# A change to a kernel

A Trainium2 kernel in Tile for eight cores. Each change is traced through the code before it is run; then its result is given, and at the end why.

## The inputs

From the reference program:

~~~python
kernel_name = 'mk_flamingo_gated_d1_seqx_r4_3bbf6c'
~~~

The reference program's inputs, by name, type and shape, before any split over the cores:

~~~text
x: bfloat16 [16, 256, 256]
ctx_1024: bfloat16 [16, 256, 256]
g_xattn: bfloat16 [1]
g_ffn: bfloat16 [1]
L0_xattn_Wq: bfloat16 [256, 256]
L0_xattn_bq: bfloat16 [256]
L0_xattn_Wk: bfloat16 [256, 256]
L0_xattn_bk: bfloat16 [256]
L0_xattn_Wv: bfloat16 [256, 256]
L0_xattn_bv: bfloat16 [256]
L0_xattn_Wo: bfloat16 [256, 256]
L0_xattn_bo: bfloat16 [256]
L0_ffn_w_router: bfloat16 [256, 8]
L0_ffn_w1: bfloat16 [8, 256, 512]
L0_ffn_w3: bfloat16 [8, 256, 512]
L0_ffn_w2: bfloat16 [8, 512, 256]
L0_ffn_ws1: bfloat16 [256, 512]
L0_ffn_ws3: bfloat16 [256, 512]
L0_ffn_ws2: bfloat16 [512, 256]
~~~

## The kernel

This version passes the check below.

~~~python
from concourse import mybir
import concourse.bass as bass
dt = mybir.dt
AF = mybir.ActivationFunctionType
ALU = mybir.AluOpType
AX = mybir.AxisListType
BF, F32 = dt.bfloat16, dt.float32
CAP = 128.0
UNSAFE_SQ = (4.0 * 60.0) ** 2
def input_shard_spec():
    ax = ("core_a", "core_b", "hbm")
    return {"x": (ax, None, None), "ctx_1024": (ax, None, None)}
def kernel(tc, ins, outs):
    nc = tc.nc
    x, ctx, out = ins["x"], ins["ctx_1024"], outs[0]
    w = {k[3:]: v for k, v in ins.items() if k.startswith("L0_")}
    with (
        tc.sbuf_pool(name="cst", bufs=1) as C,
        tc.sbuf_pool(name="wk", bufs=3) as W,
        tc.psum_pool(name="ps2", bufs=2) as P2,
        tc.psum_pool(name="ps3", bufs=3) as P3,
        tc.psum_pool(name="ps1", bufs=1) as P1,
    ):
        ones = C.tile([128, 128], BF, name="ones")
        nc.vector.memset(ones[:], 1.0)
        zrow = C.tile([128, 512], BF, name="zrow")
        nc.vector.memset(zrow[:], 0.0)
        ident = C.tile([128, 128], BF, name="ident")
        nc.gpsimd.affine_select(out=ident[:], in_=ones[:], compare_op=ALU.is_equal, fill=0.0, base=0,
                                pattern=[[-1, 128]], channel_multiplier=1)
        mhalf = C.tile([128, 2], F32, name="mhalf")
        nc.vector.memset(mhalf[:], -0.5)
        wn = {nm: C.tile([128, 2, 256], BF, name=nm + "_n") for nm in ("Wk", "Wq", "Wv", "Wo")}
        x_sb = C.tile([128, 2, 2, 256], BF, name="x_sb")
        c_sb = C.tile([128, 2, 2, 256], BF, name="c_sb")
        def ldw(eng, nm):
            eng.dma_start(out=wn[nm][:], in_=w["xattn_" + nm][:, :].rearrange("(t p) d -> p t d", p=128))
        def ldc(eng, b):
            eng.dma_start(out=c_sb[:, b], in_=ctx[b].rearrange("(t p) d -> p t d", p=128))
        def ldx(eng, g):
            eng.dma_start(out=x_sb[:, g], in_=x[:, g * 128:(g + 1) * 128, :].rearrange("b p d -> p b d"))
        bqr = C.tile([1, 256], BF, name="bqr")
        bvb = C.tile([128, 256], BF, name="bvb")
        bob = C.tile([128, 256], BF, name="bob")
        gx = C.tile([128, 2], BF, name="gx")
        wr = C.tile([128, 2, 8], BF, name="wr")
        ldx(nc.sync, 0)
        ldc(nc.scalar, 0)
        ldw(nc.sync, "Wk")
        ldw(nc.scalar, "Wq")
        warm = C.tile([128, 2], F32, name="warm")
        nc.scalar.activation(warm[:], mhalf[:], AF.Exp)
        nc.sync.dma_start(out=bqr[:], in_=w["xattn_bq"][None, :])
        ldw(nc.sync, "Wv")
        nc.sync.dma_start(out=bvb[:], in_=w["xattn_bv"][None, :].to_broadcast([128, 256]))
        ldc(nc.sync, 1)
        ldx(nc.sync, 1)
        nc.sync.dma_start(out=gx[:, 0:1], in_=ins["g_xattn"][None, :].to_broadcast([128, 1]))
        nc.sync.dma_start(out=gx[:, 1:2], in_=ins["g_ffn"][None, :].to_broadcast([128, 1]))
        ldw(nc.sync, "Wo")
        nc.sync.dma_start(out=bob[:], in_=w["xattn_bo"][None, :].to_broadcast([128, 256]))
        nc.sync.dma_start(out=wr[:], in_=w["ffn_w_router"][:, :].rearrange("(k p) e -> p k e", p=128))
        ws1 = C.tile([128, 2, 512], BF, name="ws1")
        ws3 = C.tile([128, 2, 512], BF, name="ws3")
        ws2 = C.tile([128, 4, 256], BF, name="ws2")
        nc.sync.dma_start(out=ws1[:], in_=w["ffn_ws1"][:, :].rearrange("(k p) h -> p k h", p=128))
        nc.sync.dma_start(out=ws3[:], in_=w["ffn_ws3"][:, :].rearrange("(k p) h -> p k h", p=128))
        nc.sync.dma_start(out=ws2[:], in_=w["ffn_ws2"][:, :].rearrange("(k p) d -> p k d", p=128))
        w1 = C.tile([128, 8, 2, 512], BF, name="w1")
        w3 = C.tile([128, 8, 2, 512], BF, name="w3")
        w2 = C.tile([128, 8, 4, 256], BF, name="w2")
        for e in range(8):
            nc.sync.dma_start(out=w1[:, e], in_=w["ffn_w1"][e].rearrange("(k p) h -> p k h", p=128))
            nc.sync.dma_start(out=w3[:, e], in_=w["ffn_w3"][e].rearrange("(k p) h -> p k h", p=128))
            nc.sync.dma_start(out=w2[:, e], in_=w["ffn_w2"][e].rearrange("(k p) d -> p k d", p=128))
        pm = P1.tile([128, 512], F32, name="pm", tag="o")
        def warm_pe(n, cols=512):
            for _ in range(n):
                nc.tensor.matmul(pm[:, 0:cols], ones[:], zrow[:, 0:cols], start=True, stop=True)
        warm_pe(6)
        V = C.tile([128, 2, 2, 16, 17], BF, name="V")
        nc.gpsimd.memset(V[:, :, :, :, 16:17], 1.0)
        hb = C.tile([128, 8], BF, name="hb")
        with nc.allow_low_precision("sums of zeros and a single one"):
            nc.vector.tensor_reduce(hb[:], ident[:].rearrange("p (j d) -> p j d", d=16), axis=AX.X, op=ALU.add)
        mcol = C.tile([128, 2], F32, name="mcol")
        nc.vector.tensor_reduce(mcol[:], hb[:].rearrange("p (i r) -> p r i", r=2), axis=AX.X, op=ALU.add)
        ltri = C.tile([128, 128], BF, name="ltri")
        nc.gpsimd.affine_select(out=ltri[:], in_=ones[:], compare_op=ALU.is_gt, fill=0.0, base=0,
                                pattern=[[1, 128]], channel_multiplier=-1)
        iota1 = C.tile([128, 128], BF, name="iota1")
        nc.gpsimd.iota(iota1[:], pattern=[[1, 128]], base=1, channel_multiplier=0, allow_small_or_imprecise_dtypes=True)
        bcol = C.tile([128, 2], F32, name="bcol")
        tg = C.tile([128, 2], F32, name="tg")
        def tr(dst, src):
            nc.tensor.transpose(dst, src, ident[:])
        def copy(eng, dst, src):
            if eng == "a":
                nc.scalar.copy(dst, src)
            else:
                nc.vector.tensor_copy(dst, src)
        def wT(nm, eng, scale=None, P=P3, tag="m"):
            t = C.tile([128, 2, 256], BF, name=nm + "_T")
            pt = P.tile([128, 2, 2, 128], BF, name="pt", tag=tag)
            for k in range(2):
                for r in range(2):
                    tr(pt[:, k, r, :], wn[nm][:, r, k * 128:(k + 1) * 128])
            if scale is not None:
                nc.vector.tensor_scalar(t[:], pt[:].rearrange("p k r f -> p k (r f)"), scale, None, ALU.mult)
            else:
                copy(eng, t[:], pt[:].rearrange("p k r f -> p k (r f)"))
            return t
        def transT(srcs, dst, eng):
            pt = P3.tile([128, 2, 2, 128], BF, name="pt", tag="m")
            for i, s in enumerate(srcs):
                for k in range(2):
                    tr(pt[:, k, i, :], s[:, k * 128:(k + 1) * 128])
            copy(eng, dst, pt[:].rearrange("p k r f -> p k (r f)"))
        def layernorm(src, dst, eng=None):
            n = src.shape[1]
            st = W.tile([128, n, 6], F32, name="st", tag="st")
            mv = W.tile([128, n, 2], F32, name="mv", tag="mv")
            for i in range(n):
                nc.vector.bn_stats(st[:, i, :], src[:, i, :])
                nc.vector.bn_aggr(mv[:, i, :], st[:, i, :])
            ve = W.tile([128, n], F32, name="ve", tag="ve")
            nc.vector.tensor_scalar(ve[:], mv[:, :, 1], 1e-5, None, ALU.add)
            rs = W.tile([128, n], F32, name="rs", tag="rs")
            nc.gpsimd.tensor_tensor(rs[:], ve[:], mhalf[:, 0:n], ALU.pow)
            for i in range(n):
                (eng or nc.vector).tensor_scalar(dst[:, i, :], src[:, i, :], mv[:, i, 0:1], rs[:, i:i + 1], ALU.subtract, ALU.mult)
        kT = C.tile([128, 2, 2, 256], BF, name="kT")
        qr = C.tile([128, 2, 2, 256], BF, name="qr")
        qT = C.tile([128, 2, 2, 2, 2, 128], BF, name="qT")
        xn = C.tile([128, 2, 2, 256], BF, name="xn")
        cT = C.tile([128, 2, 2, 256], BF, name="cT")
        xnT = C.tile([128, 2, 2, 256], BF, name="xnT")
        def kproj(b, h, eng):
            pp = P3.tile([128, 256], F32, name="pp", tag="m")
            for k in range(2):
                nc.tensor.matmul(pp[:], wkT[:, k, h * 128:(h + 1) * 128], cT[:, b, k, :], start=k == 0, stop=k == 1)
            copy(eng, kT[:, b, h], pp[:])
        def vproj(b):
            pp = P3.tile([128, 2, 256], F32, name="pp", tag="m")
            for t in range(2):
                for k in range(2):
                    nc.tensor.matmul(pp[:, t, :], cT[:, b, k, t * 128:(t + 1) * 128], wvT[:, k, :], start=k == 0, stop=k == 1)
            for t in range(2):
                nc.vector.tensor_tensor(V[:, b, t, :, 0:16], pp[:, t].rearrange("p (h d) -> p h d", d=16),
                                        bvb[:].rearrange("p (h d) -> p h d", d=16), ALU.add)
        def xtrans(g, bs, eng):
            n = len(bs)
            pt = P3.tile([128, 2, n * 128], BF, name="pt", tag="m")
            for i, b in enumerate(bs):
                for k in range(2):
                    tr(pt[:, k, i * 128:(i + 1) * 128], xn[:, g, b, k * 128:(k + 1) * 128])
            copy(eng, xnT[:, g, :, bs[0] * 128:(bs[0] + n) * 128], pt[:])
        def qproj(g, bs, h, eng):
            n = len(bs) * 128
            cols = slice(bs[0] * 128, bs[0] * 128 + n)
            pp = P3.tile([128, n], F32, name="pp", tag="m")
            for k in range(2):
                nc.tensor.matmul(pp[:], wqT[:, k, h * 128:(h + 1) * 128], xnT[:, g, k, cols], start=k == 0, stop=k == 1)
            if eng == "a":
                nc.scalar.activation(qr[:, g, h, cols], pp[:], AF.Identity, bias=bcol[:, h:h + 1])
            else:
                nc.vector.tensor_scalar(qr[:, g, h, cols], pp[:], bcol[:, h:h + 1], None, ALU.add)
            for par in range(2):
                nc.vector.tensor_scalar(qT[:, g, par, h].rearrange("p b t -> p (b t)")[:, cols], qr[:, g, h, cols],
                                        mcol[:, par:par + 1], None, ALU.mult)
        x2 = C.tile([128, 2, 2, 256], F32, name="x2")
        xb = C.tile([128, 2, 2, 256], F32, name="xb")
        xn2 = C.tile([128, 2, 2, 256], BF, name="xn2")
        xn2T = C.tile([128, 2, 2, 256], BF, name="xn2T")
        pos, pTs = {}, {}
        def S(j):
            g, b, h, ip = j // 8, (j // 4) % 2, (j // 2) % 2, 2 * (j % 2)
            ps = P2.tile([128, 2, 2, 2, 128], F32, name="ps", tag="s")
            for kc in range(2):
                for i in range(2):
                    r = 32 * (ip + i)
                    nc.tensor.matmul(ps[:, i, kc], kT[r:r + 32, b, h, kc * 128:(kc + 1) * 128],
                                     qT[r:r + 32, g, :, h, b, :], start=True, stop=True)
            pT = W.tile([128, 2, 2, 2, 128], BF, name="pT", tag="pT", bufs=4)
            nc.scalar.activation(pT[:], ps[:], AF.Exp, scale=0.25)
            pTs[j] = pT
        def PV(j):
            b, h, ip = (j // 4) % 2, (j // 2) % 2, 2 * (j % 2)
            if j % 4 == 0:
                pos[j // 4] = P1.tile([128, 16, 17], F32, name="po", tag="o")
            po, pT = pos[j // 4], pTs[j]
            for i in range(2):
                for par in range(2):
                    hd = h * 8 + 2 * (ip + i) + par
                    for kc in range(2):
                        nc.tensor.matmul(po[:, hd, :], pT[:, i, kc, par, :], V[:, b, kc, hd, :], start=kc == 0, stop=kc == 1)
        ons, oTs = {}, {}
        def norm(u):
            po = pos[u]
            rec = W.tile([128, 16], F32, name="rec", tag="rec")
            nc.vector.reciprocal(rec[:], po[:, :, 16])
            on = W.tile([128, 256], BF, name="on", tag="on")
            nc.vector.tensor_tensor(on[:].rearrange("p (h d) -> p h d", d=16), po[:, :, 0:16],
                                    rec[:].unsqueeze(2).to_broadcast([128, 16, 16]), ALU.mult)
            ons[u] = on
        def post1a(u):
            g, b = u // 2, u % 2
            on = ons[u]
            pt = P3.tile([128, 256], BF, name="pt", tag="m")
            for k in range(2):
                tr(pt[:, k * 128:(k + 1) * 128], on[:, k * 128:(k + 1) * 128])
            oT = W.tile([128, 256], BF, name="oT", tag="oT")
            nc.vector.tensor_copy(oT[:], pt[:])
            oTs[u] = oT
        def post1b(u):
            g, b = u // 2, u % 2
            oT = oTs[u]
            pw = P3.tile([128, 256], F32, name="pw", tag="m")
            for k in range(2):
                nc.tensor.matmul(pw[:], oT[:, k * 128:(k + 1) * 128], woT[:, k, :], start=k == 0, stop=k == 1)
            nc.vector.tensor_tensor(x2[:, g, b, :], pw[:], xb[:, g, b, :], ALU.add)
            layernorm(x2[:, g, b:b + 1, :], xn2[:, g, b:b + 1, :])
        lgs = [C.tile([128, 2, 8], F32, name=f"lg{g}") for g in range(2)]
        def post2(u):
            g, b = u // 2, u % 2
            pt2 = P3.tile([128, 2, 128], BF, name="pt2", tag="m")
            for k in range(2):
                tr(pt2[:, k, :], xn2[:, g, b, k * 128:(k + 1) * 128])
            nc.vector.tensor_copy(xn2T[:, g, :, b * 128:(b + 1) * 128], pt2[:])
            pl = P3.tile([128, 8], F32, name="pl", tag="m")
            for k in range(2):
                nc.tensor.matmul(pl[:], xn2T[:, g, k, b * 128:(b + 1) * 128], wr[:, k, :], start=k == 0, stop=k == 1)
            nc.vector.tensor_copy(lgs[g][:, b, :], pl[:])
        M = C.tile([128, 2, 2, 8], BF, name="M")
        cwb = C.tile([128, 2, 2, 8], BF, name="cwb")
        rks = [C.tile([128, 2, 8], F32, name=f"rk{g}") for g in range(2)]
        cw2 = C.tile([128, 2, 2, 8], F32, name="cw2")
        csort = C.tile([128, 2, 8], F32, name="csort")
        ctop = C.tile([128, 2, 8], F32, name="ctop")
        code = C.tile([1, 2], dt.int32, name="code")
        codes = [None, None]
        frac8 = C.tile([128, 8], F32, name="frac8")
        nc.gpsimd.iota(frac8[:], pattern=[[1, 8]], base=0, channel_multiplier=0, allow_small_or_imprecise_dtypes=True)
        unsafe = C.tile([1, 1], F32, name="unsafe")
        def bounds():
            sqk = C.tile([128, 2, 2, 256], BF, name="sqk")
            sqq = C.tile([128, 2, 2, 256], BF, name="sqq")
            for b in range(2):
                nc.gpsimd.tensor_tensor(sqk[:, b], kT[:, b], kT[:, b], ALU.mult)
            for g in range(2):
                nc.gpsimd.tensor_tensor(sqq[:, g], qr[:, g], qr[:, g], ALU.mult)
            pb = P3.tile([128, 2, 8, 8], F32, name="pb", tag="m")
            for i, sq in enumerate((sqk, sqq)):
                for j in range(8):
                    nc.tensor.matmul(pb[:, i, j, :], sq[:, j // 4, (j // 2) % 2, (j % 2) * 128:(j % 2 + 1) * 128], hb[:], start=True, stop=True)
            mk = W.tile([128, 2], BF, name="mk", tag="mk")
            nc.vector.tensor_reduce(mk[:], pb[:].rearrange("p i j h -> p i (j h)"), axis=AX.X, op=ALU.max)
            pk = P3.tile([1, 2, 128], F32, name="pk", tag="m")
            for i in range(2):
                nc.tensor.matmul(pk[:, i, :], mk[:, i:i + 1], ident[:], start=True, stop=True)
            kk = W.tile([1, 2], F32, name="kk", tag="kk")
            nc.vector.tensor_reduce(kk[:], pk[:], axis=AX.X, op=ALU.max)
            nc.vector.tensor_scalar(unsafe[:], kk[:, 0:1], kk[:, 1:2], UNSAFE_SQ, ALU.mult, ALU.is_gt)
            nc.vector.tensor_scalar(unsafe[:], unsafe[:], 4.0, None, ALU.mult)
        def flags(g):
            pn = P3.tile([128, 8], F32, name="pn", tag="m")
            for b in range(2):
                nc.tensor.matmul(pn[:], ones[:], M[:, g, b, :], start=b == 0, stop=b == 1)
            nc.vector.scalar_tensor_tensor(csort[:, g], frac8[:], 1.0 / 16.0, pn[:], ALU.mult, ALU.add)
            cf = W.tile([1, 9], F32, name="cf", tag="cf")
            nc.vector.tensor_scalar(cf[:, 0:8], csort[0:1, g], CAP + 0.75, None, ALU.is_gt)
            nc.vector.tensor_copy(cf[:, 8:9], unsafe[:])
            cs = W.tile([1, 1], F32, name="cs", tag="cs")
            nc.vector.tensor_reduce(cs[:], cf[:], axis=AX.X, op=ALU.add)
            nc.vector.tensor_copy(code[:, g:g + 1], cs[:])
            codes[g] = nc.values_load(code[0:1, g:g + 1], min_val=0, max_val=12)
        def overflow(g, i):
            nc.vector.max(ctop[:, g], csort[:, g])
            sel = W.tile([128, 8], F32, name="sel", tag="sel")
            nc.vector.tensor_scalar(sel[:], csort[:, g], ctop[:, g, i:i + 1], None, ALU.is_equal)
            tmp = W.tile([128, 2, 8], F32, name="tmp", tag="tmp")
            ei = W.tile([128, 1], F32, name="ei", tag="ei")
            nc.vector.tensor_tensor(tmp[:, 0], sel[:], frac8[:], ALU.mult)
            nc.vector.tensor_reduce(ei[:], tmp[:, 0], axis=AX.X, op=ALU.add)
            eint = W.tile([1, 1], dt.int32, name="eint", tag="eint")
            nc.vector.tensor_copy(eint[:], ei[0:1, :])
            e = nc.tensor.value_load(eint[0:1, 0:1], min_val=0, max_val=7)
            rki = W.tile([128, 2], F32, name="rki", tag="rki")
            cwi = W.tile([128, 2], BF, name="cwi", tag="cwi")
            for src, dst in ((rks[g][:], rki), (cwb[:, g], cwi)):
                nc.vector.tensor_tensor(tmp[:], src, sel[:].unsqueeze(1).to_broadcast([128, 2, 8]), ALU.mult)
                with nc.allow_low_precision("one nonzero term"):
                    nc.vector.tensor_reduce(dst[:], tmp[:], axis=AX.X, op=ALU.add)
            G = W.tile([128, 2, 128], BF, name="Go", tag="Go", bufs=1)
            for t in range(2):
                nc.vector.tensor_scalar(G[:, t], iota1[:], CAP, rki[:, t:t + 1], ALU.add, ALU.is_equal)
            px = P3.tile([128, 2, 128], F32, name="pxo", tag="m")
            for k in range(2):
                for t in range(2):
                    nc.tensor.matmul(px[:, k], xn2[:, g, t, k * 128:(k + 1) * 128], G[:, t], start=t == 0, stop=t == 1)
            xo = W.tile([128, 2, 128], BF, name="xo", tag="xo", bufs=1)
            nc.vector.tensor_copy(xo[:], px[:])
            pc = P3.tile([128, 1], F32, name="pco", tag="m")
            for t in range(2):
                nc.tensor.matmul(pc[:], G[:, t], cwi[:, t:t + 1], start=t == 0, stop=t == 1)
            cs = W.tile([128, 1], F32, name="cso", tag="cso")
            nc.vector.tensor_scalar(cs[:], pc[:], tg3[:, 2:3], None, ALU.mult)
            pg = P3.tile([128, 2, 128], BF, name="pgo", tag="m")
            for t in range(2):
                tr(pg[:, t], G[:, t])
            gt = W.tile([128, 2, 128], BF, name="gto", tag="gto", bufs=1)
            nc.vector.tensor_copy(gt[:], pg[:])
            p = P2.tile([128, 2, 4, 128], F32, name="p", tag="s")
            for wi, wt in enumerate((w1, w3)):
                wf = wt[:].rearrange("p e k h -> p (e k h)")
                for c in range(4):
                    for k in range(2):
                        nc.tensor.matmul(p[:, wi, c], wf[:, bass.ds(e * 1024 + (k * 512 + c * 128), 128)], xo[:, k],
                                         start=k == 0, stop=k == 1)
            h = W.tile([128, 4, 128], BF, name="h", tag="h")
            act_mul(h[:], p[:, 0], p[:, 1], [128, 4, 128], False, None)
            py = P3.tile([128, 256], F32, name="py", tag="m")
            wf = w2[:].rearrange("p e c d -> p (e c d)")
            for c in range(4):
                nc.tensor.matmul(py[:], h[:, c], wf[:, bass.ds(e * 1024 + c * 256, 256)], start=c == 0, stop=c == 3)
            ys = W.tile([128, 256], BF, name="ys", tag="ys")
            nc.vector.tensor_scalar(ys[:], py[:], cs[:], None, ALU.mult)
            for t in range(2):
                nc.tensor.matmul(accs[g][:, t, :], gt[:, t], ys[:], start=False, stop=True, skip_group_check=True)
        def redo(g):
            for b in range(2):
                po = P3.tile([128, 16, 17], F32, name="po", tag="m")
                for hd in range(16):
                    h, i, par = hd // 8, (hd % 8) // 2, hd % 2
                    ps = P2.tile([128, 256], F32, name="psq", tag="s")
                    nc.tensor.matmul(ps[:], qT[32 * i:32 * i + 32, g, par, h, b, :], kT[32 * i:32 * i + 32, b, h, :], start=True, stop=True)
                    mx = W.tile([128, 1], F32, name="mx", tag="mx")
                    nc.vector.tensor_reduce(mx[:], ps[:], axis=AX.X, op=ALU.max)
                    nc.vector.tensor_scalar(mx[:], mx[:], -0.25, None, ALU.mult)
                    pe = W.tile([128, 256], BF, name="pe", tag="on")
                    nc.scalar.activation(pe[:], ps[:], AF.Exp, bias=mx[:], scale=0.25)
                    pt = P3.tile([128, 2, 128], BF, name="pt", tag="m")
                    for k in range(2):
                        tr(pt[:, k], pe[:, k * 128:(k + 1) * 128])
                    pT = W.tile([128, 2, 128], BF, name="pTr", tag="oT")
                    nc.vector.tensor_copy(pT[:], pt[:])
                    for k in range(2):
                        nc.tensor.matmul(po[:, hd, :], pT[:, k], V[:, b, k, hd, :], start=k == 0, stop=k == 1)
                u = 2 * g + b
                pos[u] = po
                norm(u)
                post1a(u)
                post1b(u)
                post2(u)
            route(g)
            nc.vector.tensor_scalar(cw2[:, g], cwb[:, g], tg3[:, 2:3], None, ALU.mult)
            for cp in range(2):
                SG1(g, cp, False)
            SG2(g, accs[g])
            for e in range(8):
                hs = W.tile([128, 4, 256], BF, name="hs", tag="hs")
                for cp in range(2):
                    p = P2.tile([128, 2, 2, 256], F32, name="p", tag="s")
                    for wi, wt in enumerate((w1, w3)):
                        for ci in range(2):
                            c = cp * 2 + ci
                            for k in range(2):
                                nc.tensor.matmul(p[:, wi, ci, :], wt[:, e, k, c * 128:(c + 1) * 128], xn2T[:, g, k, :],
                                                 start=k == 0, stop=k == 1)
                    act_mul(hs[:, cp * 2:cp * 2 + 2, :], p[:, 0], p[:, 1], [128, 2, 256], False, None)
                for t in range(2):
                    py = P3.tile([128, 256], F32, name="py", tag="m")
                    for c in range(4):
                        nc.tensor.matmul(py[:], hs[:, c, t * 128:(t + 1) * 128], w2[:, e, c, :], start=c == 0, stop=c == 3)
                    nc.vector.scalar_tensor_tensor(x2[:, g, t, :], py[:], cw2[:, g, t, e:e + 1], x2[:, g, t, :], ALU.mult, ALU.add)
        def route(g):
            lg = lgs[g]
            m8 = W.tile([128, 2, 8], F32, name="m8", tag="m8")
            for b in range(2):
                nc.vector.max(m8[:, b, :], lg[:, b, :])
            nc.vector.tensor_tensor(M[:, g], lg[:], m8[:, :, 1:2].to_broadcast([128, 2, 8]), ALU.is_ge)
            pr = P3.tile([128, 2, 8], F32, name="pr", tag="m")
            nc.tensor.matmul(pr[:, 0, :], ltri[:], M[:, g, 0, :], start=True, stop=True)
            nc.tensor.matmul(pr[:, 1, :], ltri[:], M[:, g, 1, :], start=True, stop=False)
            nc.tensor.matmul(pr[:, 1, :], ones[:], M[:, g, 0, :], start=False, stop=True)
            df = W.tile([128, 2, 8], F32, name="df", tag="df")
            nc.vector.tensor_tensor(df[:], lg[:], m8[:, :, 0:1].to_broadcast([128, 2, 8]), ALU.subtract)
            ex = W.tile([128, 2, 8], F32, name="ex", tag="ex")
            nc.scalar.activation(ex[:], df[:], AF.Exp)
            rk = rks[g]
            nc.vector.scalar_tensor_tensor(rk[:], pr[:], 1.0, M[:, g], ALU.add, ALU.mult)
            sm = W.tile([128, 2], F32, name="sm", tag="sm")
            nc.vector.tensor_reduce(sm[:], ex[:], axis=AX.X, op=ALU.add)
            rc = W.tile([128, 2], F32, name="rc", tag="rc")
            nc.vector.reciprocal(rc[:], sm[:])
            nc.vector.tensor_tensor(ex[:], ex[:], M[:, g], ALU.mult)
            nc.vector.tensor_tensor(cwb[:, g], ex[:], rc[:].unsqueeze(2).to_broadcast([128, 2, 8]), ALU.mult)
        def act_mul(h_out, p1, p3, shape, tanh_form, scal):
            sl = W.tile(shape, BF, name="sl", tag="sl")
            if tanh_form:
                nc.scalar.activation(sl[:], p1, AF.Tanh, scale=0.5)
                u = W.tile(shape, BF, name="u", tag="u")
                nc.vector.scalar_tensor_tensor(u[:], sl[:], 1.0, p1, ALU.add, ALU.mult)
                sl = u
            else:
                nc.scalar.activation(sl[:], p1, AF.Silu)
            if scal is None:
                nc.vector.tensor_tensor(h_out, p3, sl[:], ALU.mult)
            else:
                nc.vector.scalar_tensor_tensor(h_out, p3, scal, sl[:], ALU.mult, ALU.mult)
        accs, hss = {}, {}
        def SG1(g, cp, tanh_form):
            if cp == 0:
                hss[g] = W.tile([128, 4, 256], BF, name="hs", tag="hs")
            hs = hss[g]
            p = P2.tile([128, 2, 2, 256], F32, name="p", tag="s")
            for wi, wt in enumerate((ws1, ws3)):
                for ci in range(2):
                    c = cp * 2 + ci
                    for k in range(2):
                        nc.tensor.matmul(p[:, wi, ci, :], wt[:, k, c * 128:(c + 1) * 128], xn2T[:, g, k, :],
                                         start=k == 0, stop=k == 1)
            act_mul(hs[:, cp * 2:cp * 2 + 2, :], p[:, 0], p[:, 1], [128, 2, 256], tanh_form, tg3[:, 1:2] if tanh_form else tg3[:, 0:1])
        def SG2(g, acc=None):
            if acc is None:
                acc = (P1 if g else P3).tile([128, 2, 256], F32, name="acc", tag="mo"[g])
                accs[g] = acc
            nc.tensor.matmul(acc[:].rearrange("p a b -> p (a b)"), zrow[0:1, 0:128], zrow[0:1, :], start=True, stop=False, skip_group_check=True)
            hs = hss[g]
            for t in range(2):
                for c in range(4):
                    nc.tensor.matmul(acc[:, t, :], hs[:, c, t * 128:(t + 1) * 128], ws2[:, c, :], start=False, stop=False,
                                     skip_group_check=True)
        Gs = [C.tile([128, 2, 8, 128], BF, name=f"G{g}") for g in range(2)]
        GTs = [C.tile([128, 8, 2, 128], BF, name=f"GT{g}") for g in range(2)]
        xgs = [C.tile([128, 2, 2, 512], BF, name=f"xg{g}") for g in range(2)]
        csls = [C.tile([128, 8], F32, name=f"csl{g}") for g in range(2)]
        def Gbuild(g, hf):
            for e in range(4 * hf, 4 * hf + 4):
                for t in range(2):
                    nc.vector.tensor_scalar(Gs[g][:, t, e, :], iota1[:], rks[g][:, t, e:e + 1], None, ALU.is_equal)
        def gather(g, hf):
            px = P2.tile([128, 2, 512], F32, name="px", tag="s")
            for k in range(2):
                for t in range(2):
                    nc.tensor.matmul(px[:, k, :], xn2[:, g, t, k * 128:(k + 1) * 128],
                                     Gs[g][:, t, 4 * hf:4 * hf + 4, :].rearrange("p e r -> p (e r)"), start=t == 0, stop=t == 1)
                copy("av"[k], xgs[g][:, hf, k], px[:, k])
        def gslot(g, ntanh):
            pc = P3.tile([128, 8], F32, name="pc", tag="m")
            for e in range(8):
                for t in range(2):
                    nc.tensor.matmul(pc[:, e:e + 1], Gs[g][:, t, e, :], cwb[:, g, t, e:e + 1], start=t == 0, stop=t == 1)
            if ntanh:
                nc.vector.tensor_scalar(csls[g][:, 0:ntanh], pc[:, 0:ntanh], tg3[:, 0:1], None, ALU.mult)
            nc.vector.tensor_scalar(csls[g][:, ntanh:8], pc[:, ntanh:8], tg3[:, 2:3], None, ALU.mult)
        def gtrans(g, hf, eng):
            pg = P3.tile([128, 4, 2, 128], BF, name="pg", tag="m")
            for e in range(4):
                for t in range(2):
                    tr(pg[:, e, t, :], Gs[g][:, t, 4 * hf + e, :])
            copy(eng, GTs[g][:, 4 * hf:4 * hf + 4], pg[:])
        hts, yss = {}, {}
        def G1(g, e, tanh_form):
            p = P2.tile([128, 2, 4, 128], F32, name="p", tag="s")
            for wi, wt in enumerate((w1[:, e], w3[:, e])):
                for c in range(4):
                    for k in range(2):
                        nc.tensor.matmul(p[:, wi, c, :], wt[:, k, c * 128:(c + 1) * 128],
                                         xgs[g][:, e // 4, k, (e % 4) * 128:(e % 4 + 1) * 128], start=k == 0, stop=k == 1)
            h = W.tile([128, 4, 128], BF, name="h", tag="h")
            act_mul(h[:], p[:, 0], p[:, 1], [128, 4, 128], tanh_form, None)
            hts[g, e] = h
        def G2(g, e):
            h = hts[g, e]
            py = P3.tile([128, 256], F32, name="py", tag="m")
            for c in range(4):
                nc.tensor.matmul(py[:], h[:, c, :], w2[:, e, c, :], start=c == 0, stop=c == 3)
            ys = W.tile([128, 256], BF, name="ys", tag="ys")
            nc.scalar.mul(ys[:], py[:], csls[g][:, e:e + 1])
            yss[g, e] = ys
        def SC(g, e):
            for t in range(2):
                nc.tensor.matmul(accs[g][:, t, :], GTs[g][:, e, t, :], yss[g, e][:], start=False, stop=e == 7 and t == 1, skip_group_check=True)
        mine = C.tile([128, 2, 2, 256], BF, name="mine")
        every = [C.tile([128, 8, 512], BF, name=f"every{g}") for g in range(2)]
        def finish(g):
            def total():
                nc.vector.tensor_tensor(mine[:, g], accs[g][:], x2[:, g], ALU.add)
            total()
            with tc.If(codes[g] > 0):
                overflow(g, 0)
                total()
            with tc.collective(replica_groups=[list(range(8))], shared_outs=[every[g][:]], sems=1) as cc:
                (recv,) = cc.sems
                cc.remote_dma_broadcast_einops(every[g][:], mine[:, g].rearrange("p t d -> p (t d)"),
                                               remote_sem=recv, repeat="R p f -> S p R f")
                cc.wait_inc(recv, 16, acquire=[every[g][:]])
            for b in range(2):
                nc.sync.dma_start(out=out[:, g * 128:(g + 1) * 128, :].rearrange("(r b) p d -> b p r d", b=2)[b],
                                  in_=every[g][:].rearrange("p r (b d) -> b p r d", b=2)[b])
        transT([c_sb[:, 0, t, :] for t in range(2)], cT[:, 0], "a")
        layernorm(x_sb[:, 0, 0:1], xn[:, 0, 0:1])
        wkT = wT("Wk", "v")
        wqT = wT("Wq", "a", P=P2, tag="s")
        xtrans(0, (0,), "v")
        warm_pe(1, 128)
        for h in range(2):
            nc.tensor.matmul(pm[:, h:h + 1], bqr[:, h * 128:(h + 1) * 128], ones[0:1, 0:1], start=True, stop=True)
        nc.vector.tensor_copy(bcol[:], pm[:, 0:2])
        kproj(0, 0, "a")
        wvT = wT("Wv", "v", P=P2, tag="s")
        qproj(0, (0,), 0, "v")
        S(0)
        kproj(0, 1, "a")
        qproj(0, (0,), 1, "v")
        S(1)
        transT([c_sb[:, 1, t, :] for t in range(2)], cT[:, 1], "v")
        layernorm(x_sb[:, 0, 1:2], xn[:, 0, 1:2])
        vproj(0)
        S(2)
        xtrans(0, (1,), "v")
        PV(0)
        kproj(1, 0, "v")
        S(3)
        qproj(0, (1,), 0, "v")
        PV(1)
        kproj(1, 1, "v")
        qproj(0, (1,), 1, "v")
        S(4)
        PV(2)
        vproj(1)
        S(5)
        PV(3)
        norm(0)
        nc.scalar.activation(tg[:], gx[:], AF.Tanh)
        tg3 = C.tile([128, 3], F32, name="tg3")
        for i, s in enumerate((1.0 / 3.0, 1.0 / 6.0, 2.0 / 3.0)):
            nc.gpsimd.tensor_scalar(tg3[:, i:i + 1], tg[:, 1:2], s, None, ALU.mult)
        tbo = C.tile([128, 256], F32, name="tbo")
        nc.gpsimd.tensor_scalar(tbo[:], bob[:], tg[:, 0:1], None, ALU.mult)
        nc.gpsimd.tensor_tensor(xb[:, 0, 0, :], tbo[:], x_sb[:, 0, 0, :], ALU.add)
        woT = wT("Wo", "v", scale=tg[:, 0:1])
        S(6)
        PV(4)
        post1a(0)
        layernorm(x_sb[:, 1], xn[:, 1], nc.gpsimd)
        S(7)
        PV(5)
        post1b(0)
        for g, b in ((0, 1), (1, 0), (1, 1)):
            nc.gpsimd.tensor_tensor(xb[:, g, b, :], tbo[:], x_sb[:, g, b, :], ALU.add)
        xtrans(1, (0, 1), "v")
        PV(6)
        qproj(1, (0, 1), 0, "v")
        qproj(1, (0, 1), 1, "v")
        bounds()
        S(8)
        PV(7)
        norm(1)
        post2(0)
        S(9)
        PV(8)
        post1a(1)
        S(10)
        PV(9)
        post1b(1)
        S(11)
        PV(10)
        post2(1)
        S(12)
        PV(11)
        norm(2)
        route(0)
        SG1(0, 0, True)
        S(13)
        PV(12)
        post1a(2)
        Gbuild(0, 0)
        S(14)
        PV(13)
        post1b(2)
        SG1(0, 1, True)
        Gbuild(0, 1)
        flags(0)
        S(15)
        PV(14)
        post2(2)
        gather(0, 0)
        PV(15)
        norm(3)
        gather(0, 1)
        SG2(0)
        post1a(3)
        NT = 2
        G1(0, 0, True)
        post1b(3)
        gslot(0, NT)
        gtrans(0, 0, "a")
        G1(0, 1, True)
        G2(0, 0)
        post2(3)
        route(1)
        gtrans(0, 1, "a")
        G1(0, 2, NT > 2)
        G2(0, 1)
        SC(0, 0)
        Gbuild(1, 0)
        flags(1)
        for e in range(2, 8):
            if e < 7:
                G1(0, e + 1, False)
            else:
                SG1(1, 0, False)
            if e == 3:
                Gbuild(1, 1)
            G2(0, e)
            SC(0, e - 1)
            if e == 4:
                gather(1, 0)
            if e == 5:
                gather(1, 1)
            if e == 6:
                gslot(1, 0)
        SG1(1, 1, False)
        SC(0, 7)
        finish(0)
        gtrans(1, 0, "v")
        SG2(1)
        gtrans(1, 1, "v")
        G1(1, 0, False)
        for e in range(8):
            if e < 7:
                G1(1, e + 1, False)
            G2(1, e)
            if e > 0:
                SC(1, e - 1)
        SC(1, 7)
        finish(1)
~~~

## The check

Each version is built for the chip and then run in the instruction-level simulator with its race detector on. The run must end, and the outputs must be finite and agree with the reference within bounds. A version can fail by a data race, a semaphore race, a deadlock, NaN or inf, wrong values, a read of memory that it has not written, or a refusal by the build. The simulator fills memory that was never written with NaN and refuses most reads of bytes that still belong to an earlier tile. Tile gives a tile its slot at its first write; tiles of one tag take their slots in the order in which the code first writes them, while other ready work may be reordered; a deadlock over slots is found when the kernel is built.

## Change 1, to the kernel above

~~~diff
--- before.py
+++ after.py
@@ -60,15 +60,13 @@
         ldw(nc.sync, "Wo")
         nc.sync.dma_start(out=bob[:], in_=w["xattn_bo"][None, :].to_broadcast([128, 256]))
         nc.sync.dma_start(out=wr[:], in_=w["ffn_w_router"][:, :].rearrange("(k p) e -> p k e", p=128))
-        ws1 = C.tile([128, 2, 512], BF, name="ws1")
-        ws3 = C.tile([128, 2, 512], BF, name="ws3")
-        ws2 = C.tile([128, 4, 256], BF, name="ws2")
-        nc.sync.dma_start(out=ws1[:], in_=w["ffn_ws1"][:, :].rearrange("(k p) h -> p k h", p=128))
-        nc.sync.dma_start(out=ws3[:], in_=w["ffn_ws3"][:, :].rearrange("(k p) h -> p k h", p=128))
-        nc.sync.dma_start(out=ws2[:], in_=w["ffn_ws2"][:, :].rearrange("(k p) d -> p k d", p=128))
-        w1 = C.tile([128, 8, 2, 512], BF, name="w1")
-        w3 = C.tile([128, 8, 2, 512], BF, name="w3")
-        w2 = C.tile([128, 8, 4, 256], BF, name="w2")
+        w1 = C.tile([128, 9, 2, 512], BF, name="w1")
+        w3 = C.tile([128, 9, 2, 512], BF, name="w3")
+        w2 = C.tile([128, 9, 4, 256], BF, name="w2")
+        ws1, ws3, ws2 = w1[:, 8], w3[:, 8], w2[:, 8]
+        nc.sync.dma_start(out=ws1, in_=w["ffn_ws1"][:, :].rearrange("(k p) h -> p k h", p=128))
+        nc.sync.dma_start(out=ws3, in_=w["ffn_ws3"][:, :].rearrange("(k p) h -> p k h", p=128))
+        nc.sync.dma_start(out=ws2, in_=w["ffn_ws2"][:, :].rearrange("(k p) d -> p k d", p=128))
         for e in range(8):
             nc.sync.dma_start(out=w1[:, e], in_=w["ffn_w1"][e].rearrange("(k p) h -> p k h", p=128))
             nc.sync.dma_start(out=w3[:, e], in_=w["ffn_w3"][e].rearrange("(k p) h -> p k h", p=128))
@@ -234,9 +232,10 @@
         M = C.tile([128, 2, 2, 8], BF, name="M")
         cwb = C.tile([128, 2, 2, 8], BF, name="cwb")
         rks = [C.tile([128, 2, 8], F32, name=f"rk{g}") for g in range(2)]
-        cw2 = C.tile([128, 2, 2, 8], F32, name="cw2")
+        cw2 = C.tile([128, 2, 9], F32, name="cw2")
+        onr = C.tile([128, 2, 256], BF, name="onr")
         csort = C.tile([128, 2, 8], F32, name="csort")
-        ctop = C.tile([128, 2, 8], F32, name="ctop")
+        ctop = C.tile([128, 2, 16], F32, name="ctop")
         code = C.tile([1, 2], dt.int32, name="code")
         codes = [None, None]
         frac8 = C.tile([128, 8], F32, name="frac8")
@@ -275,9 +274,8 @@
             nc.vector.tensor_copy(code[:, g:g + 1], cs[:])
             codes[g] = nc.values_load(code[0:1, g:g + 1], min_val=0, max_val=12)
         def overflow(g, i):
-            nc.vector.max(ctop[:, g], csort[:, g])
             sel = W.tile([128, 8], F32, name="sel", tag="sel")
-            nc.vector.tensor_scalar(sel[:], csort[:, g], ctop[:, g, i:i + 1], None, ALU.is_equal)
+            nc.vector.tensor_scalar(sel[:], csort[:, g], ctop[:, g, bass.ds(i, 1)], None, ALU.is_equal)
             tmp = W.tile([128, 2, 8], F32, name="tmp", tag="tmp")
             ei = W.tile([128, 1], F32, name="ei", tag="ei")
             nc.vector.tensor_tensor(tmp[:, 0], sel[:], frac8[:], ALU.mult)
@@ -328,51 +326,69 @@
             for t in range(2):
                 nc.tensor.matmul(accs[g][:, t, :], gt[:, t], ys[:], start=False, stop=True, skip_group_check=True)
         def redo(g):
+            kf, qf = kT[:].rearrange("p b h t -> p (b h t)"), qT[:, g].rearrange("p r h b t -> p (r h b t)")
+            vf, of = V[:].rearrange("p b k h d -> p (b k h d)"), onr[:].rearrange("p b d -> p (b d)")
             for b in range(2):
-                po = P3.tile([128, 16, 17], F32, name="po", tag="m")
-                for hd in range(16):
-                    h, i, par = hd // 8, (hd % 8) // 2, hd % 2
-                    ps = P2.tile([128, 256], F32, name="psq", tag="s")
-                    nc.tensor.matmul(ps[:], qT[32 * i:32 * i + 32, g, par, h, b, :], kT[32 * i:32 * i + 32, b, h, :], start=True, stop=True)
-                    mx = W.tile([128, 1], F32, name="mx", tag="mx")
-                    nc.vector.tensor_reduce(mx[:], ps[:], axis=AX.X, op=ALU.max)
-                    nc.vector.tensor_scalar(mx[:], mx[:], -0.25, None, ALU.mult)
-                    pe = W.tile([128, 256], BF, name="pe", tag="on")
-                    nc.scalar.activation(pe[:], ps[:], AF.Exp, bias=mx[:], scale=0.25)
-                    pt = P3.tile([128, 2, 128], BF, name="pt", tag="m")
+                pma = P3.tile([128, 256], F32, name="pma", tag="m")
+                pmb = P3.tile([128, 2, 128], BF, name="pmb", tag="m")
+                with tc.For_i(0, 2) as h:
+                    po = P2.tile([128, 8, 17], F32, name="pr", tag="s")
+                    kh = W.tile([128, 256], BF, name="kh", tag="kh", bufs=1)
+                    qh = W.tile([128, 2, 128], BF, name="qh", tag="qh", bufs=1)
+                    vh = W.tile([128, 2, 8, 17], BF, name="vh", tag="vh", bufs=1)
+                    nc.vector.tensor_copy(kh[:], kf[:, bass.ds(h * 256 + b * 512, 256)])
+                    for par in range(2):
+                        nc.vector.tensor_copy(qh[:, par], qf[:, bass.ds(h * 256 + (par * 512 + b * 128), 128)])
                     for k in range(2):
-                        tr(pt[:, k], pe[:, k * 128:(k + 1) * 128])
-                    pT = W.tile([128, 2, 128], BF, name="pTr", tag="oT")
-                    nc.vector.tensor_copy(pT[:], pt[:])
-                    for k in range(2):
-                        nc.tensor.matmul(po[:, hd, :], pT[:, k], V[:, b, k, hd, :], start=k == 0, stop=k == 1)
+                        nc.vector.tensor_copy(vh[:, k].rearrange("p j d -> p (j d)"), vf[:, bass.ds(h * 136 + (b * 2 + k) * 272, 136)])
+                    for j in range(8):
+                        r, par = 32 * (j // 2), j % 2
+                        ps, pt = pma, pmb
+                        nc.tensor.matmul(ps[:], qh[r:r + 32, par], kh[r:r + 32], start=True, stop=True)
+                        mx = W.tile([128, 1], F32, name="mx", tag="mx")
+                        nc.vector.tensor_reduce(mx[:], ps[:], axis=AX.X, op=ALU.max)
+                        nc.vector.tensor_scalar(mx[:], mx[:], -0.25, None, ALU.mult)
+                        pe = W.tile([128, 256], BF, name="pe", tag="on")
+                        nc.scalar.activation(pe[:], ps[:], AF.Exp, bias=mx[:], scale=0.25)
+                        for k in range(2):
+                            tr(pt[:, k], pe[:, k * 128:(k + 1) * 128])
+                        pT = W.tile([128, 2, 128], BF, name="pTr", tag="oT")
+                        nc.vector.tensor_copy(pT[:], pt[:])
+                        for k in range(2):
+                            nc.tensor.matmul(po[:, j, :], pT[:, k], vh[:, k, j], start=k == 0, stop=k == 1)
+                    rec = W.tile([128, 8], F32, name="rec", tag="rec")
+                    nc.vector.reciprocal(rec[:], po[:, :, 16])
+                    nc.vector.tensor_tensor(of[:, bass.ds(h * 128 + b * 256, 128)].rearrange("p (h d) -> p h d", d=16), po[:, :, 0:16],
+                                            rec[:].unsqueeze(2).to_broadcast([128, 8, 16]), ALU.mult)
+            for b in range(2):
                 u = 2 * g + b
-                pos[u] = po
-                norm(u)
+                ons[u] = onr[:, b]
                 post1a(u)
                 post1b(u)
                 post2(u)
             route(g)
-            nc.vector.tensor_scalar(cw2[:, g], cwb[:, g], tg3[:, 2:3], None, ALU.mult)
-            for cp in range(2):
-                SG1(g, cp, False)
-            SG2(g, accs[g])
-            for e in range(8):
+            nc.vector.tensor_scalar(cw2[:, :, 0:8], cwb[:, g], tg3[:, 2:3], None, ALU.mult)
+            nc.vector.tensor_copy(cw2[:, :, 8:9], tg3[:, 0:1].unsqueeze(1).to_broadcast([128, 2, 1]))
+            w1f, w3f = (wt[:].rearrange("p e k h -> p (e k h)") for wt in (w1, w3))
+            w2f, cwf = w2[:].rearrange("p e c d -> p (e c d)"), cw2[:].rearrange("p t e -> p (t e)")
+            py2 = P3.tile([128, 2, 256], F32, name="py2", tag="m")
+            with tc.For_i(0, 9) as e:
                 hs = W.tile([128, 4, 256], BF, name="hs", tag="hs")
                 for cp in range(2):
                     p = P2.tile([128, 2, 2, 256], F32, name="p", tag="s")
-                    for wi, wt in enumerate((w1, w3)):
+                    for wi, wf in enumerate((w1f, w3f)):
                         for ci in range(2):
                             c = cp * 2 + ci
                             for k in range(2):
-                                nc.tensor.matmul(p[:, wi, ci, :], wt[:, e, k, c * 128:(c + 1) * 128], xn2T[:, g, k, :],
+                                nc.tensor.matmul(p[:, wi, ci, :], wf[:, bass.ds(e * 1024 + (k * 512 + c * 128), 128)], xn2T[:, g, k, :],
                                                  start=k == 0, stop=k == 1)
                     act_mul(hs[:, cp * 2:cp * 2 + 2, :], p[:, 0], p[:, 1], [128, 2, 256], False, None)
                 for t in range(2):
-                    py = P3.tile([128, 256], F32, name="py", tag="m")
+                    py = py2[:, t]
                     for c in range(4):
-                        nc.tensor.matmul(py[:], hs[:, c, t * 128:(t + 1) * 128], w2[:, e, c, :], start=c == 0, stop=c == 3)
-                    nc.vector.scalar_tensor_tensor(x2[:, g, t, :], py[:], cw2[:, g, t, e:e + 1], x2[:, g, t, :], ALU.mult, ALU.add)
+                        nc.tensor.matmul(py, hs[:, c, t * 128:(t + 1) * 128], w2f[:, bass.ds(e * 1024 + c * 256, 256)], start=c == 0, stop=c == 3)
+                    nc.vector.scalar_tensor_tensor(x2[:, g, t, :], py, cwf[:, bass.ds(e + t * 9, 1)], x2[:, g, t, :], ALU.mult, ALU.add)
+            nc.vector.tensor_copy(mine[:, g], x2[:, g])
         def route(g):
             lg = lgs[g]
             m8 = W.tile([128, 2, 8], F32, name="m8", tag="m8")
@@ -489,8 +505,13 @@
                 nc.vector.tensor_tensor(mine[:, g], accs[g][:], x2[:, g], ALU.add)
             total()
             with tc.If(codes[g] > 0):
-                overflow(g, 0)
-                total()
+                with tc.If(codes[g] > 3) as c:
+                    redo(g)
+                with c.Else():
+                    nc.vector.max(ctop[:, g, 0:8], csort[:, g])
+                    with tc.For_i(0, codes[g]) as i:
+                        overflow(g, i)
+                    total()
             with tc.collective(replica_groups=[list(range(8))], shared_outs=[every[g][:]], sems=1) as cc:
                 (recv,) = cc.sems
                 cc.remote_dma_broadcast_einops(every[g][:], mine[:, g].rearrange("p t d -> p (t d)"),
~~~

### Trace

1. The hunks in order.
 - Weights: `w1`, `w3`, `w2` grow to 9 entries; `ws1, ws3, ws2` become views of entry 8, filled by the same three DMAs.
 - State: `cw2` loses its `g` axis and becomes [128,2,9]; `onr` [128,2,256] BF is new; `ctop` widens to 16 columns.
 - `overflow`: the `max` leaves the function; the scalar operand becomes `ctop[:, g, bass.ds(i, 1)]`.
 - `redo`, which nothing called before, is rewritten: `For_i` over `h`, PSUM tiles `pma`, `pmb`, `py2` in tag "m" and `pr` in tag "s", SBUF tags "kh", "qh", "vh", then `For_i` over 9 experts.
 - `finish`: a nested If/Else selects `redo(g)` or a loop of `overflow(g, i)`.

2. Weights. `w1` has 9*2*512*2 = 18432 bytes; before it was 16384 plus 2048 for `ws1`. `w2` likewise is 16384+2048. Space is unchanged here. `SG1` uses `wt[:, k, c * 128:(c + 1) * 128]` on a view [128,2,512], and `SG2` uses `ws2[:, c, :]` on [128,4,256]; both fit. Entries 0 to 7 are written by the expert loop and entry 8 by the shared DMAs, before their readers in program order. The additions are 1024 bytes for `onr`, 512+512+544 for the loop copies and small change, so no space sum is called for.

3. Does `finish(0)` run out of "m" slots? P3 has three. `SG2(0)` put `accs[0]` there, and its last access is the `total()` of the Else branch, so it occupies one slot all through `redo(0)`. `pma` and `pmb` take the other two, both first written in the `h` loop. The loop body writes no other "m" tile: scores go to `pma`, transposes to `pmb`, and `po` is in P2 tag "s". At b=1 the new pair needs the slots of the first pair, whose accessors all lie in the finished loop. Then `post1a`, `post1b` and `post2` use short-lived tiles with two slots free, each read by a following copy or add. `route` uses one. `py2` then takes one for the expert loop, which writes no other "m" tile. The count closes at three.

4. Tag "s" has two slots of 4096 bytes. `pr` [128,8,17] F32 is 544 bytes, one per trip. In the expert loop `p` is written twice per trip, each consumed by `act_mul`. The "hs" tag has three slots; `hss[1]` stays live across `finish(0)` for `SG2(1)`, leaving two for one loop tile. That holds.

5. Indices of the `h` loop. `kT` per partition is (b,h,256): `h * 256 + b * 512`; last h=1,b=1 gives 768, ending at 1024. `qT[:, g]` is (par,h,b,128): `h * 256 + (par * 512 + b * 128)`; the last is 896, ending at 1024. `V` is (b,k,16,17): `h * 136 + (b * 2 + k) * 272`; the last is 136+816 = 952, ending at 1088 = 2*2*272. `onr`: `h * 128 + b * 256`; the last is 384, ending at 512. With j=0..7, r=32*(j//2) and par=j%2, matching head h*8+2*i+par in `PV`. All of `onr` is written before `post1a` reads `ons[u] = onr[:, b]`.

6. Can row tiles collide in `pma`'s bank? The matmul of j=1 uses rows 0..31, that of j=2 rows 32..63, into one bank. The PSUM page of the Trainium skill says that different row tiles writing one bank at the same time raise a collision. Here j=2's write must follow the `tensor_reduce` and the Exp that read j=1's scores, so j=1's matmul has completed. The Exp needs `mx`, so VectorE and ScalarE do not read that bank together either. Across trips the loop's back edge is a full barrier.

7. Accumulation flags. `po[:, j, :]` runs start at k=0 and stop at k=1 before j+1 starts; `py2[:, 0]` completes before `py2[:, 1]` starts. The same PSUM page has `first_mm` clear bits over the bank and not the data, so finished columns survive. `accs[g]` has its own bank, and the repeated `start=False` adds in `overflow` keep accumulating there, since no other start touches that bank.

8. Expert loop. `e * 1024 + (k * 512 + c * 128)` at e=8, k=1, c=3 gives 9088, ending at 9216 = 9*1024. `w2f` ends at 8192+768+256 = 9216. `cwf` index `e + t * 9` reaches 17 of 18. Columns 0..7 come from `cwb[:, g]` times `tg3[:, 2:3]`; column 8 from `tg3[:, 0:1]`, the 1/3 factor that the Silu form of `SG1` used. `x2` was rewritten by `post1b`, so residual plus nine terms is the full sum; then `mine[:, g]` is copied from it. The values agree.

9. Do the branch conditions agree? `cf` counts columns above 128.75. The 256 tokens give 512 picks, so at most three experts exceed 128 (ties in `is_ge` aside). `unsafe` adds 4. Hence `codes[g] > 3` means unsafe scores, and the Else loop runs i=0..2 at most. `max` writes columns 0..7 of `ctop`; the declared bound of 12 gives i up to 11, inside the 16 columns, while unwritten columns 8..15 are not read at run time. The outer If excludes zero trips. Ranks above 128 up to 256 fit `iota1` plus `CAP`.

10. Operand legality. `scalar_tensor_tensor` has `py` as its only PSUM tensor, with `x2` in SBUF. Copies into `kh`, `qh`, `vh` are SBUF to SBUF at partition 0 on VectorE. `qh[r:r+32, par]` and `kh[r:r+32]` share a row start of 0, 32, 64 or 96. One new form is a [P,1] scalar at a register offset, `ctop[:, g, bass.ds(i, 1)]` and `cwf[...]`; the Trainium skill does not say whether the build takes it. Dynamic matmul slices already occur in `overflow`. The step default of `For_i(0, 2)` is likewise a builder matter that is not printed.

11. Names: `mine`, `tg3`, `accs` exist when `finish` first calls `redo`. `c.Else()` directly follows its If. Both branches leave `mine[:, g]` complete before the collective, and nothing later reads group 0's rewritten routing.

12. Forecast: no fault follows from the printed lines. The riskiest access is tag "m" in `redo(0)`, closed by `pma` and `pmb` being declared once per b, with `po` in P2. What remains open is the builder's acceptance of register-offset scalars and of loops nested in branches. A pass is expected.

Verdict before the run: it passes the check (chance of passing: 71 in 100).

### Result

The version passed the check.

## Why change 1 passed

A near version deadlocked:

~~~text
concourse.bass_interp.DeadlockException: Deadlock detected!
Tile pt_1331 (needed by I-1303, BassTileLoopBlock from kernel.py::332) is waiting for a slot of tag 'm' of pool 'ps3' (bufs=3); only 1 of that tag's slots is held (by acc_865), but this control-flow block can't start until as many are free as its body uses.
If the tiles on a line above must be live at the same time, raise bufs= for their tag or give some of them another tag.
Core 0 deadlocked waiting for tile slot pt_1331 (space=PSUM, bytes=262144, tag=Some("m_ps3_104")) in instruction I-1303
[cut]
~~~

From that version to this one (the hunks that bear on the fault; 2 others are left out):

~~~diff
--- before.py
+++ after.py
@@ -330,6 +330,8 @@
             vf, of = V[:].rearrange("p b k h d -> p (b k h d)"), onr[:].rearrange("p b d -> p (b d)")
             for b in range(2):
+                pma = P3.tile([128, 256], F32, name="pma", tag="m")
+                pmb = P3.tile([128, 2, 128], BF, name="pmb", tag="m")
                 with tc.For_i(0, 2) as h:
-                    po = P3.tile([128, 8, 17], F32, name="pr", tag="m")
+                    po = P2.tile([128, 8, 17], F32, name="pr", tag="s")
                     kh = W.tile([128, 256], BF, name="kh", tag="kh", bufs=1)
                     qh = W.tile([128, 2, 128], BF, name="qh", tag="qh", bufs=1)
@@ -342,5 +344,5 @@
                     for j in range(8):
                         r, par = 32 * (j // 2), j % 2
-                        ps = P2.tile([128, 256], F32, name="psq", tag="s")
+                        ps, pt = pma, pmb
                         nc.tensor.matmul(ps[:], qh[r:r + 32, par], kh[r:r + 32], start=True, stop=True)
                         mx = W.tile([128, 1], F32, name="mx", tag="mx")
@@ -349,5 +351,4 @@
                         pe = W.tile([128, 256], BF, name="pe", tag="on")
                         nc.scalar.activation(pe[:], ps[:], AF.Exp, bias=mx[:], scale=0.25)
-                        pt = P3.tile([128, 2, 128], BF, name="pt", tag="m")
                         for k in range(2):
                             tr(pt[:, k], pe[:, k * 128:(k + 1) * 128])
~~~

The change could most easily have broken on the slots of tag "m" in `P3`, which has three, while `accs[0]` holds one through `finish(0)`. The message states the rule: a control-flow block cannot start until as many slots of a tag are free as its body uses.

In the near version the `For_i` over `h` wrote `po` and `pt` in tag "m" inside its body. The message names a `pt` tile, a `BassTileLoopBlock`, and one held slot, `acc_865`. Two slots were free and did not suffice, so the body counted as using more than two, which with `bufs=3` is all three; the message does not print that number.

Here `pma = P3.tile([128, 256], F32, name="pma", tag="m")` and `pmb` are declared before the loop, though each gets its slot at its first write, inside the loop, and `po = P2.tile([128, 8, 17], F32, name="pr", tag="s")` moves to the other pool. The loop body then uses two "m" slots, for `pma` and `pmb`, and two are free: with `accs[0]` they fill the three. In the expert loop `py2` likewise stands outside, with `py = py2[:, t]` within, so `py2` is the only "m" tile that the body writes; its other PSUM tile is `p` in tag "s".

The single score buffer also keeps row tiles apart: each head's matmul into `pma` must follow the previous head's `tensor_reduce` and Exp.

On a chip. No chip run of this version is shown, and a pass in the simulator leaves that open.

The trace in hindsight. The forecast was right. Step 3 decided it: three slots, with `accs[0]`, `pma` and `pmb` in them and no other "m" tile in the loop body. It counted live tiles and did not state the message's rule that a block cannot start until as many slots are free as its body uses.

The pass settles the doubts of steps 10 and 12: the build takes the register-offset scalars `ctop[:, g, bass.ds(i, 1)]` and `cwf[...]`, the default step of `For_i`, and loops nested in branches. Those rested on unprinted builder behaviour.

Step 9's split rests on recounted numbers: 512 picks allow at most three experts above 128, and `unsafe` adds 4. Whether the check's inputs enter either arm is not shown; the pass therefore does not by itself confirm the values that `redo` and `overflow` compute.

To carry over. When a loop or branch body in Tile allocates from a tag and uses no tile of that tag that is already live, check that as many slots of that tag are free before the block starts as the body uses; a tile that stays live across it, as the accumulator `accs[0]` does across the `h` loop, leaves one fewer free.
